# Chunk row numbers for the one-hot comparison held in a PSUM bank

A Trainium2 kernel in raw Bass, reviewed for correctness before it was run.

## The reference

~~~python
import numpy as np
import jax
import jax.numpy as jnp
def _softmax(x, axis=-1):
    return jax.nn.softmax(x, axis=axis)
def _gelu(x):
    return jax.nn.gelu(x, approximate=True)
def _silu(x):
    return jax.nn.silu(x)
def _sigmoid(x):
    return jax.nn.sigmoid(x)
def _layernorm(x, axis=-1, eps=1e-05):
    m = jnp.mean(x, axis=axis, keepdims=True)
    v = jnp.var(x, axis=axis, keepdims=True)
    return (x - m) / jnp.sqrt(v + eps)
def _scatter_add(tgt, idx, src, axis=0):
    return tgt.at[idx].add(src)
def _segment_sum(src, seg, n):
    return jax.ops.segment_sum(src, seg, n)
kernel_name = 'mk_dlrm_tower_d1_rec_r8_15f584'
def setup_inputs(seed: int=0):
    np.random.seed(seed)
    _w = jnp.asarray
    def _rec_inputs():
        import jax
        import jax.numpy as jnp
        _tk = jax.random.key(seed)
        dense_ctx = jax.random.normal(jax.random.fold_in(_tk, 190), (512, 16), jnp.float32)
        ids = jnp.stack([jax.random.randint(jax.random.fold_in(_tk, 200 + f), (512,), 0, v, jnp.int32) for f, v in enumerate([1000, 12500, 1250, 1250, 1250, 1000, 12500, 12500, 1000, 1000, 1250, 1250, 12500, 1000, 1250, 12500, 12500, 1000, 1250, 1000, 12500, 12500, 1000, 1250, 1250, 1000, 1250, 1000, 1000, 1000, 1000, 1250])], axis=1)
        tbl_0 = 0.05 * jax.random.normal(jax.random.fold_in(_tk, 500 + 0), (1000, 256), jnp.float32)
        tbl_1 = 0.05 * jax.random.normal(jax.random.fold_in(_tk, 500 + 1), (12500, 256), jnp.float32)
        tbl_2 = 0.05 * jax.random.normal(jax.random.fold_in(_tk, 500 + 2), (1250, 256), jnp.float32)
        tbl_3 = 0.05 * jax.random.normal(jax.random.fold_in(_tk, 500 + 3), (1250, 256), jnp.float32)
        tbl_4 = 0.05 * jax.random.normal(jax.random.fold_in(_tk, 500 + 4), (1250, 256), jnp.float32)
        tbl_5 = 0.05 * jax.random.normal(jax.random.fold_in(_tk, 500 + 5), (1000, 256), jnp.float32)
        tbl_6 = 0.05 * jax.random.normal(jax.random.fold_in(_tk, 500 + 6), (12500, 256), jnp.float32)
        tbl_7 = 0.05 * jax.random.normal(jax.random.fold_in(_tk, 500 + 7), (12500, 256), jnp.float32)
        tbl_8 = 0.05 * jax.random.normal(jax.random.fold_in(_tk, 500 + 8), (1000, 256), jnp.float32)
        tbl_9 = 0.05 * jax.random.normal(jax.random.fold_in(_tk, 500 + 9), (1000, 256), jnp.float32)
        tbl_10 = 0.05 * jax.random.normal(jax.random.fold_in(_tk, 500 + 10), (1250, 256), jnp.float32)
        tbl_11 = 0.05 * jax.random.normal(jax.random.fold_in(_tk, 500 + 11), (1250, 256), jnp.float32)
        tbl_12 = 0.05 * jax.random.normal(jax.random.fold_in(_tk, 500 + 12), (12500, 256), jnp.float32)
        tbl_13 = 0.05 * jax.random.normal(jax.random.fold_in(_tk, 500 + 13), (1000, 256), jnp.float32)
        tbl_14 = 0.05 * jax.random.normal(jax.random.fold_in(_tk, 500 + 14), (1250, 256), jnp.float32)
        tbl_15 = 0.05 * jax.random.normal(jax.random.fold_in(_tk, 500 + 15), (12500, 256), jnp.float32)
        tbl_16 = 0.05 * jax.random.normal(jax.random.fold_in(_tk, 500 + 16), (12500, 256), jnp.float32)
        tbl_17 = 0.05 * jax.random.normal(jax.random.fold_in(_tk, 500 + 17), (1000, 256), jnp.float32)
        tbl_18 = 0.05 * jax.random.normal(jax.random.fold_in(_tk, 500 + 18), (1250, 256), jnp.float32)
        tbl_19 = 0.05 * jax.random.normal(jax.random.fold_in(_tk, 500 + 19), (1000, 256), jnp.float32)
        tbl_20 = 0.05 * jax.random.normal(jax.random.fold_in(_tk, 500 + 20), (12500, 256), jnp.float32)
        tbl_21 = 0.05 * jax.random.normal(jax.random.fold_in(_tk, 500 + 21), (12500, 256), jnp.float32)
        tbl_22 = 0.05 * jax.random.normal(jax.random.fold_in(_tk, 500 + 22), (1000, 256), jnp.float32)
        tbl_23 = 0.05 * jax.random.normal(jax.random.fold_in(_tk, 500 + 23), (1250, 256), jnp.float32)
        tbl_24 = 0.05 * jax.random.normal(jax.random.fold_in(_tk, 500 + 24), (1250, 256), jnp.float32)
        tbl_25 = 0.05 * jax.random.normal(jax.random.fold_in(_tk, 500 + 25), (1000, 256), jnp.float32)
        tbl_26 = 0.05 * jax.random.normal(jax.random.fold_in(_tk, 500 + 26), (1250, 256), jnp.float32)
        tbl_27 = 0.05 * jax.random.normal(jax.random.fold_in(_tk, 500 + 27), (1000, 256), jnp.float32)
        tbl_28 = 0.05 * jax.random.normal(jax.random.fold_in(_tk, 500 + 28), (1000, 256), jnp.float32)
        tbl_29 = 0.05 * jax.random.normal(jax.random.fold_in(_tk, 500 + 29), (1000, 256), jnp.float32)
        tbl_30 = 0.05 * jax.random.normal(jax.random.fold_in(_tk, 500 + 30), (1000, 256), jnp.float32)
        tbl_31 = 0.05 * jax.random.normal(jax.random.fold_in(_tk, 500 + 31), (1250, 256), jnp.float32)
        _rk = jax.random.fold_in(_tk, 7)
        W_top1 = 0.0441942 * jax.random.normal(jax.random.fold_in(_tk, 801), (512, 512), jnp.float32)
        W_top2 = 0.0441942 * jax.random.normal(jax.random.fold_in(_tk, 802), (512, 256), jnp.float32)
        W_top3 = 0.0625 * jax.random.normal(jax.random.fold_in(_tk, 803), (256, 1), jnp.float32)
        b_top1 = jnp.zeros((512,), jnp.float32)
        b_top2 = jnp.zeros((256,), jnp.float32)
        return (dense_ctx, ids, tbl_0, tbl_1, tbl_2, tbl_3, tbl_4, tbl_5, tbl_6, tbl_7, tbl_8, tbl_9, tbl_10, tbl_11, tbl_12, tbl_13, tbl_14, tbl_15, tbl_16, tbl_17, tbl_18, tbl_19, tbl_20, tbl_21, tbl_22, tbl_23, tbl_24, tbl_25, tbl_26, tbl_27, tbl_28, tbl_29, tbl_30, tbl_31, W_top1, b_top1, W_top2, b_top2, W_top3)
    dense_ctx, ids, tbl_0, tbl_1, tbl_2, tbl_3, tbl_4, tbl_5, tbl_6, tbl_7, tbl_8, tbl_9, tbl_10, tbl_11, tbl_12, tbl_13, tbl_14, tbl_15, tbl_16, tbl_17, tbl_18, tbl_19, tbl_20, tbl_21, tbl_22, tbl_23, tbl_24, tbl_25, tbl_26, tbl_27, tbl_28, tbl_29, tbl_30, tbl_31, W_top1, b_top1, W_top2, b_top2, W_top3 = _rec_inputs()
    def _L0_rec_setup():
        import jax, jax.numpy as jnp
        import numpy as np
        B, N, D = (1024, 32, 256)
        key = jax.random.key(seed)
        x = jax.random.normal(key, (B, N, D), dtype=jnp.float32)
        return {'x': x}
    _L0_rec_all = _L0_rec_setup()
    _L0_rec_in = {k: v for k, v in _L0_rec_all.items() if k in ()}
    del _L0_rec_all
    return {'dense_ctx': dense_ctx, 'ids': ids, 'tbl_0': tbl_0, 'tbl_1': tbl_1, 'tbl_2': tbl_2, 'tbl_3': tbl_3, 'tbl_4': tbl_4, 'tbl_5': tbl_5, 'tbl_6': tbl_6, 'tbl_7': tbl_7, 'tbl_8': tbl_8, 'tbl_9': tbl_9, 'tbl_10': tbl_10, 'tbl_11': tbl_11, 'tbl_12': tbl_12, 'tbl_13': tbl_13, 'tbl_14': tbl_14, 'tbl_15': tbl_15, 'tbl_16': tbl_16, 'tbl_17': tbl_17, 'tbl_18': tbl_18, 'tbl_19': tbl_19, 'tbl_20': tbl_20, 'tbl_21': tbl_21, 'tbl_22': tbl_22, 'tbl_23': tbl_23, 'tbl_24': tbl_24, 'tbl_25': tbl_25, 'tbl_26': tbl_26, 'tbl_27': tbl_27, 'tbl_28': tbl_28, 'tbl_29': tbl_29, 'tbl_30': tbl_30, 'tbl_31': tbl_31, 'W_top1': W_top1, 'b_top1': b_top1, 'W_top2': W_top2, 'b_top2': b_top2, 'W_top3': W_top3}
def reference(dense_ctx, ids, tbl_0, tbl_1, tbl_2, tbl_3, tbl_4, tbl_5, tbl_6, tbl_7, tbl_8, tbl_9, tbl_10, tbl_11, tbl_12, tbl_13, tbl_14, tbl_15, tbl_16, tbl_17, tbl_18, tbl_19, tbl_20, tbl_21, tbl_22, tbl_23, tbl_24, tbl_25, tbl_26, tbl_27, tbl_28, tbl_29, tbl_30, tbl_31, W_top1, b_top1, W_top2, b_top2, W_top3):
    import jax
    import jax.numpy as jnp
    def _L0_rec_ref(x):
        import jax, jax.numpy as jnp
        import numpy as np
        B, N, D = (1024, 32, 256)
        b, n, d = x.shape
        iu, ju = jnp.triu_indices(n, k=1)
        dots = jnp.einsum('bnd,bmd->bnm', x, x)
        return dots[:, iu, ju]
    e = jnp.stack([tbl_0[ids[:, 0]], tbl_1[ids[:, 1]], tbl_2[ids[:, 2]], tbl_3[ids[:, 3]], tbl_4[ids[:, 4]], tbl_5[ids[:, 5]], tbl_6[ids[:, 6]], tbl_7[ids[:, 7]], tbl_8[ids[:, 8]], tbl_9[ids[:, 9]], tbl_10[ids[:, 10]], tbl_11[ids[:, 11]], tbl_12[ids[:, 12]], tbl_13[ids[:, 13]], tbl_14[ids[:, 14]], tbl_15[ids[:, 15]], tbl_16[ids[:, 16]], tbl_17[ids[:, 17]], tbl_18[ids[:, 18]], tbl_19[ids[:, 19]], tbl_20[ids[:, 20]], tbl_21[ids[:, 21]], tbl_22[ids[:, 22]], tbl_23[ids[:, 23]], tbl_24[ids[:, 24]], tbl_25[ids[:, 25]], tbl_26[ids[:, 26]], tbl_27[ids[:, 27]], tbl_28[ids[:, 28]], tbl_29[ids[:, 29]], tbl_30[ids[:, 30]], tbl_31[ids[:, 31]]], axis=1)
    z = _L0_rec_ref(e)
    z = z.reshape(z.shape[0], -1)
    h = jnp.concatenate([z, dense_ctx], axis=1)
    h = jnp.maximum(h @ W_top1 + b_top1, 0.0)
    h = jnp.maximum(h @ W_top2 + b_top2, 0.0)
    y = h @ W_top3
    return y
_drawn_inputs = setup_inputs
def setup_inputs(seed=0):
    import zlib
    import numpy as np
    out = dict(_drawn_inputs(seed))
    spreads = {'b_top1': (0.0, 0.1), 'b_top2': (0.0, 0.1)}
    factors = {}
    for name, (base, spread) in spreads.items():
        noise = np.random.default_rng([zlib.crc32(name.encode()), seed]).standard_normal(out[name].shape)
        drawn = base * np.exp(spread * noise) if base else spread * noise
        out[name] = jnp.asarray(drawn.astype(out[name].dtype))
    for name, factor in factors.items():
        out[name] = (out[name] * factor).astype(out[name].dtype)
    return out
~~~

## The kernel before

This version passed the check below.

~~~python
from contextlib import ExitStack
import numpy as np
import concourse.bass as bass
from concourse import mybir
F32 = mybir.dt.float32
F32R = mybir.dt.float32r
I32 = mybir.dt.int32
ALU = mybir.AluOpType
ACT = mybir.ActivationFunctionType
P = 128
Q = 32
QUADS = P // Q
N_FIELDS = 32
LOOKED_UP = 6
GATHERED = N_FIELDS - LOOKED_UP
PER_GATHER = 4
SAMPLES = P // PER_GATHER
GROUP = QUADS
GROUPS = SAMPLES // GROUP
OWN_GATHERS = GATHERED // PER_GATHER
SHARED = GATHERED % PER_GATHER
SHARERS = P // (SAMPLES * SHARED)
GATHERS = OWN_GATHERS + 1, OWN_GATHERS
FILLS = [2] * (OWN_GATHERS // 2) + [1], [2] * (OWN_GATHERS // 2)
LAST_FILLS = [2] * (OWN_GATHERS // 2 - 1) + [1, 1]
BLOCK = 128
BATCHES = BLOCK // SAMPLES
AT_ONCE = 2
JJ = N_FIELDS // QUADS
KEEP = 8
ROWS = 14
TABLES = 2
TABLE_IDS = 4
ONE_HOTS = 8
AHEAD = 4
WARM_UP = 9
FIRST_IDS = 4
LAST_QUADS = range(2), range(2, QUADS)
COPIED_BY_ACT = 0, 3
TURNED_BY_ACT = 0, 1, 3
FILLS_BEHIND = {6: (0, 1, 2), 9: (3, 4, 5), 11: (6, 7, 8), 14: (9, 10, 11), 17: (12, 13, 14), 20: (15, 16, 17),
                23: (18, 19)}
EARLY = 20
FIRST_WEIGHTS = 14
KEPT_IN = {0: (2, 3), 1: (4, 5), 2: (6, 7), 3: (8,), 4: (9,), 5: (10,), 6: (11,), 7: (12,), 8: (13,), 9: (14,),
           10: (15,)}
FILLS_IN = [1, 2, 1, 2, 2, 3, 2, 3, 3, 2, 3, 2, 3, 4, 4]
ROUNDS = len(FILLS_IN)
LAYER1_IN = {5: (0, [0, 1, 2]), 6: (0, [3, 4, 5]), 7: (0, [6, 7]), 9: (1, [0, 1, 2]), 10: (1, [3, 4, 5]),
             11: (1, [6, 7]), 12: (2, [0, 1]), 13: (2, [2, 3, 4]), 14: (2, [5, 6, 7])}
RELU1_IN = {7: 0, 11: 1, 14: 2}
LAYER2_IN = {8: 0, 12: 1}
LAYER3_IN = {9: 0, 13: 1}
FOUND_BANKS = [(2, 3), (0, 1)] * 3
PRODUCTS_FREE = 5
def build_tower(nc, table, first_ids, ids, small_tables, small_ids, dense, w1, w2, b2, w3, out):
    D = table.shape[1]
    DC = D // P
    B = out.shape[1]
    NB = B // BLOCK
    NM = NB * BATCHES
    H1, H2 = w1.shape[2], w2.shape[2]
    N1, N2 = H1 // P, H2 // P
    KR, CHUNKS = small_tables.shape[1:3]
    TWOS = LOOKED_UP * CHUNKS // 2
    NG = sum(GATHERS) * NM // SHARERS
    NF = sum(len(fills) for fills in FILLS) * NM // SHARERS + 1
    assert DC == 2 and KR == P and N_FIELDS == Q and SHARERS == 2 and KEEP % SHARERS == 0
    assert NF == EARLY + sum(FILLS_IN) and ROUNDS == NM - 1
    with ExitStack() as ctx:
        def sb(name, shape, dt=F32):
            return ctx.enter_context(nc.sbuf_tensor(name, shape, dt))
        def sem(name):
            return ctx.enter_context(nc.semaphore(name))
        first_sb = sb("first_sb", [P, CHUNKS + 2 * FIRST_IDS], I32)
        chunk_rows_sb = first_sb[:, 0:CHUNKS].bitcast(F32)
        first_gather_ids = first_sb[:, CHUNKS:].rearrange("p (h i) -> p h i", h=2)
        ids_sb = sb("ids_sb", [P, 2 * (NG - FIRST_IDS)], I32)
        gather_ids = ids_sb[:].rearrange("p (h i) -> p h i", h=2)
        row_ids = sb("row_ids", [P, NG], I32)
        ident = sb("ident", [P, P])
        small_ids_sb = sb("small_ids_sb", [KR, TABLE_IDS, B], I32)
        with nc.sbuf_tensor("low", [KR, TABLES, CHUNKS, D], F32R) as low:
            pass
        small_sb = sb("small_sb", [KR, TABLES, CHUNKS, D])
        high = sb("high", [KR, TABLES, CHUNKS, D], F32R)
        with nc.sbuf_tensor("flipped", [P, BATCHES, P], F32) as flipped, nc.sbuf_tensor("h2", [P, N2, BLOCK], F32) as h2:
            pass
        one_hot = sb("one_hot", [KR, ONE_HOTS, B], F32R)
        kept = sb("kept", [P, DC, B, LOOKED_UP])
        rows = sb("rows", [P, ROWS, D])
        xt = sb("xt", [P, KEEP, DC, SAMPLES, N_FIELDS])
        pairs = sb("pairs", [P, 2, JJ, BLOCK])
        w1_sb = sb("w1_sb", [P, JJ, H1])
        w2_sb = sb("w2_sb", [P, N1, H2])
        w3_sb = sb("w3_sb", [P, N2])
        b2_sb = sb("b2_sb", [P, N2])
        h1 = sb("h1", [P, 2, N1, BLOCK])
        y = sb("y", [1, B])
        xt_ps = [ctx.enter_context(nc.psum_tensor(f"xt_ps{n}", [P, 512], F32)) for n in range(3)]
        banks = [ctx.enter_context(nc.psum_tensor(f"bank{n}", [P, 512], F32)) for n in range(5)]
        dots_ps = [bank[:, 0:GROUPS * AT_ONCE * Q].rearrange("p (g j) -> p g j", g=GROUPS) for bank in banks[2:4]]
        l1_ps = [[bank[:, n * BLOCK:(n + 1) * BLOCK] for n in range(N1)] for bank in (banks[4], banks[0])]
        l2_ps = [banks[1][:, n * BLOCK:(n + 1) * BLOCK] for n in range(N2)]
        l3_ps = banks[1][0:1, N2 * BLOCK:(N2 + 1) * BLOCK]
        flip_ps = [bank[:, 0:P] for bank in (banks[0], banks[4], banks[0], banks[3])]
        turn_ps = [bank[:, P:2 * P] for bank in (banks[0], banks[4], banks[0], banks[3])]
        last_l2_ps = [bank[:, 0:BLOCK] for bank in (xt_ps[2], xt_ps[0])]
        last_l3_ps = xt_ps[1][0:1, 0:BLOCK]
        first_ids_in = sem("first_ids_in")
        ids_in = sem("ids_in")
        first_chunk_in = sem("first_chunk_in")
        small_in = [[sem(f"small_in{k}_{c}") for c in range(0, CHUNKS, 2)] for k in range(TABLES)]
        small_ids_in = [sem(f"small_ids_in{k}") for k in range(TABLE_IDS)]
        no_pairs_zeroed = sem("no_pairs_zeroed")
        dense_in = [sem(f"dense_in{n}") for n in range(2)]
        w1_in = sem("w1_in")
        w2_in = sem("w2_in")
        biases_in = sem("biases_in")
        ident_zeroed = sem("ident_zeroed")
        ident_set = sem("ident_set")
        ids_ready = sem("ids_ready")
        high_ready = sem("high_ready")
        low_ready = sem("low_ready")
        one_hot_ready = sem("one_hot_ready")
        chunk_used = sem("chunk_used")
        found_kept = sem("found_kept")
        last_kept_dve = sem("last_kept_dve")
        gathered = [sem(f"gathered{n}") for n in range(ROWS)]
        transposed = sem("transposed")
        xt_act = sem("xt_act")
        xt_dve = sem("xt_dve")
        kept_act = sem("kept_act")
        kept_dve = sem("kept_dve")
        dots_half_done = sem("dots_half_done")
        dots_done = sem("dots_done")
        moved_act = sem("moved_act")
        moved_dve = sem("moved_dve")
        l1_done = sem("l1_done")
        h1_ready = sem("h1_ready")
        flip_done = sem("flip_done")
        flip_copied_act = sem("flip_copied_act")
        flip_copied_dve = sem("flip_copied_dve")
        turned = sem("turned")
        last_h1_act = sem("last_h1_act")
        last_h1_dve = sem("last_h1_dve")
        l2_done = sem("l2_done")
        h2_ready = sem("h2_ready")
        l3_done = sem("l3_done")
        y_ready = sem("y_ready")
        stored = sem("stored")
        def fills_of(n):
            return FILLS[n % SHARERS] if n < NM - 1 else LAST_FILLS
        def first_fill(n):
            return sum(len(fills_of(m)) for m in range(n))
        def batch_fill(f):
            n = next(m for m in range(NM) if f < first_fill(m + 1))
            return n, f - first_fill(n)
        def fill_gathers(f):
            n, u = batch_fill(f)
            first = sum(GATHERS[m % SHARERS] for m in range(n)) + sum(fills_of(n)[:u])
            return range(first, first + fills_of(n)[u])
        def by_dve(f):
            return f >= EARLY and f % 3 == 0 or f == NF - 1
        def moved_fills(f):
            on_dve = sum(by_dve(g) for g in range(f + 1))
            return f + 1 - on_dve, on_dve
        def shared(f):
            n, u = batch_fill(f)
            return n % SHARERS == 0 and u == len(FILLS[0]) - 1
        def shared_places(f):
            return xt_ps[f % 3][:, 0:DC * P].rearrange("d (b c r) -> d c b r", b=SHARERS, c=DC)
        def fill_parts(f):
            n, u = batch_fill(f)
            if shared(f):
                to = xt[:, n % KEEP:n % KEEP + SHARERS, :, :, GATHERED - SHARED:GATHERED]
                return (to.rearrange("d b c s f -> d (b c s) f"),
                        xt_ps[f % 3][:, 0:DC * P].rearrange("d (r f) -> d r f", f=SHARED))
            at, fields = PER_GATHER * sum(fills_of(n)[:u]), PER_GATHER * fills_of(n)[u]
            to = xt[:, n % KEEP, :, :, at:at + fields]
            bank = xt_ps[f % 3][:, 0:DC * SAMPLES * fields]
            return (to.rearrange("d c s (t f) -> d (c s) t f", f=PER_GATHER),
                    bank.rearrange("d (t r f) -> d r t f", r=DC * SAMPLES, f=PER_GATHER))
        def kept_parts(n):
            return (xt[:, n % KEEP, :, :, GATHERED:], kept[:, :, n * SAMPLES:(n + 1) * SAMPLES, :])
        def highs(two):
            return two + 2
        def kept_before(k, d):
            uses = [DC * e + c for e in range(k) for c in range(DC) if FOUND_BANKS[e][c] == FOUND_BANKS[k][d]]
            return uses[-1] + 1 if uses else 0
        def kept_of(tables):
            return DC * tables
        def fills_in(r):
            return range(EARLY + sum(FILLS_IN[:r]), EARLY + sum(FILLS_IN[:r + 1]))
        def round_of(f):
            return next(r for r in range(ROUNDS) if f in fills_in(r))
        def moves(n, s):
            b, at = divmod(n * SAMPLES, BLOCK)
            for q in range(QUADS):
                skip = int(q == 0)
                to = pairs[Q * q:Q * (q + 1), b % 2, skip:, at + s * GROUPS:at + (s + 1) * GROUPS]
                column = s % AT_ONCE * Q + q * JJ
                source = dots_ps[n % 2][Q * s:Q * (s + 1), :, column + skip:column + JJ]
                yield to, source.rearrange("i g j -> i j g")
        def turned_parts(m):
            return (h1[:, (NB - 1) % 2, :, m * SAMPLES:(m + 1) * SAMPLES],
                    turn_ps[m].rearrange("p (k m) -> p k m", k=N1))
        def dve_quads(n):
            return range(3) if n < NM - 2 else LAST_QUADS[0]
        def act_quads(n):
            return range(len(dve_quads(n)), QUADS)
        block = ctx.enter_context(nc.Block())
        @block.sync
        def _(sp):
            sp.dma_start(first_sb[:], first_ids).then_inc(first_ids_in, 16)
            def load_dense(b):
                sp.dma_start(pairs[0:dense.shape[0], b % 2, 0, :],
                             dense[:, b * BLOCK:(b + 1) * BLOCK]).then_inc(dense_in[b % 2], 16)
            for k in range(LOOKED_UP):
                if k >= TABLE_IDS:
                    sp.wait_ge(one_hot_ready, (k - TABLE_IDS + 1) * CHUNKS)
                if k:
                    sp.dma_start(small_ids_sb[:, k % TABLE_IDS, :], small_ids[:, k, :].to_broadcast([KR, B])
                                 ).then_inc(small_ids_in[k % TABLE_IDS], 16)
                for c in range(0, CHUNKS, 2):
                    if k >= TABLES:
                        sp.wait_ge(chunk_used, (k - TABLES) * CHUNKS + c + 2)
                    first = c
                    if k == 0 and c == 0:
                        sp.dma_start(small_sb[:, 0, 0, :], small_tables[0][:, 0, :]).then_inc(first_chunk_in, 16)
                        first = 1
                    sp.dma_start(small_sb[:, k % TABLES, first:c + 2, :],
                                 small_tables[k][:, first:c + 2, :]).then_inc(small_in[k % TABLES][c // 2], 16)
                    if k == 0 and c == 0:
                        sp.dma_start(ids_sb[:], ids).then_inc(ids_in, 16)
                if k == 1:
                    for to, source in ((b2_sb, b2), (w3_sb, w3)):
                        sp.dma_start(to[:], source).then_inc(biases_in, 16)
                    sp.wait_ge(no_pairs_zeroed, 1)
                    load_dense(0)
                    load_dense(1)
            for j in range(JJ):
                sp.wait_ge(transposed, FIRST_WEIGHTS + j)
                sp.dma_start(w1_sb[:, j, :], w1[:, j, :]).then_inc(w1_in, 16)
            sp.dma_start(w2_sb[:], w2).then_inc(w2_in, 16)
            for b in range(2, NB):
                sp.wait_ge(l1_done, N1 * (b - 1))
                load_dense(b)
            sp.wait_ge(y_ready, NB)
            sp.dma_start(out, y[:]).then_inc(stored, 16)
            sp.wait_ge(stored, 16)
        @block.gpsimd
        def _(pool):
            nc.gpsimd.memset(ident[:], 0.0).then_inc(ident_zeroed, 1)
            pool.wait_ge(ident_zeroed, 1)
            nc.gpsimd.affine_select(out=ident[:], in_=ident[:], compare_op=ALU.not_equal, fill=1.0, base=0,
                                    pattern=[[-1, P]], channel_multiplier=1).then_inc(ident_set, 1)
            pool.wait_ge(ids_ready, 1)
            for f in range(NF):
                if fill_gathers(f)[-1] >= ROWS:
                    e = next(e for e in range(f) if fill_gathers(f)[-1] - ROWS in fill_gathers(e))
                    pool.wait_ge(transposed, e + 1)
                    if e >= EARLY:
                        pool.wait_ge(dots_half_done, round_of(e) + 2)
                for i in fill_gathers(f):
                    if i == FIRST_IDS:
                        pool.wait_ge(ids_ready, 2)
                    nc.gpsimd.indirect_dma_start(
                        rows[:, i % ROWS, :], None, table, bass.IndirectOffsetOnAxis(ap=row_ids[:, i:i + 1], axis=0)
                    ).then_inc(gathered[i % ROWS], 16)
        @block.vector
        def _(dve):
            nc.vector.memset(pairs[0:Q, :, 0, :], 0.0).then_inc(no_pairs_zeroed, 1)
            dve.wait_ge(first_ids_in, 16)
            nc.vector.tensor_tensor(row_ids[:, 0:FIRST_IDS], first_gather_ids[:, 0, :], first_gather_ids[:, 1, :],
                                    ALU.add).then_inc(ids_ready, 1)
            def prepare(two):
                i = 2 * two
                k, c = divmod(i, CHUNKS)
                if c == 0:
                    dve.wait_ge(small_ids_in[k % TABLE_IDS], 16 * (k // TABLE_IDS + 1))
                if i >= ONE_HOTS:
                    dve.wait_ge(chunk_used, i - ONE_HOTS + 2)
                nc.vector.tensor_tensor(one_hot[:, i % ONE_HOTS:i % ONE_HOTS + 2, :],
                                        small_ids_sb[:, k % TABLE_IDS:k % TABLE_IDS + 1, :].to_broadcast([KR, 2, B]),
                                        chunk_rows_sb[:, c:c + 2].unsqueeze(2).to_broadcast([KR, 2, B]),
                                        ALU.is_equal).then_inc(one_hot_ready, 2)
                dve.wait_ge(high_ready, highs(two))
                k %= TABLES
                nc.vector.tensor_tensor(low[:, k, c:c + 2, :], small_sb[:, k, c:c + 2, :],
                                        high[:, k, c:c + 2, :], ALU.subtract).then_inc(low_ready, 1)
            def take_xt(f):
                if by_dve(f):
                    dve.wait_ge(transposed, f + 1)
                    nc.vector.tensor_copy(*fill_parts(f)).then_inc(xt_dve, 1)
            def take_kept(n):
                if n % 2:
                    dve.wait_ge(found_kept, kept_of(LOOKED_UP) - 1)
                    dve.wait_ge(last_kept_dve, 1)
                    if n >= KEEP:
                        dve.wait_ge(dots_done, n - KEEP + 1)
                    nc.vector.tensor_copy(*kept_parts(n)).then_inc(kept_dve, 1)
            def move(n):
                dve.wait_ge(dots_done, n + 1)
                if n % BATCHES == 0 and n // BATCHES >= 2:
                    dve.wait_ge(l1_done, N1 * (n // BATCHES - 1))
                for s in dve_quads(n):
                    for to, source in moves(n, s):
                        done = nc.vector.tensor_copy(to, source)
                done.then_inc(moved_dve, 1)
            def copy_flipped(m):
                dve.wait_ge(flip_done, m + 1)
                nc.vector.tensor_copy(flipped[:, m, :], flip_ps[m]).then_inc(flip_copied_dve, 1)
            for two in range(TWOS):
                prepare(two)
                if two == 0:
                    dve.wait_ge(ids_in, 16)
                    nc.vector.tensor_tensor(row_ids[:, FIRST_IDS:], gather_ids[:, 0, :], gather_ids[:, 1, :],
                                            ALU.add).then_inc(ids_ready, 1)
            dve.wait_ge(chunk_used, LOOKED_UP * CHUNKS)
            nc.vector.tensor_copy(kept[:, DC - 1, :, LOOKED_UP - 1], banks[FOUND_BANKS[LOOKED_UP - 1][DC - 1]][:]
                                  ).then_inc(last_kept_dve, 1)
            take_kept(1)
            for r in range(ROUNDS):
                if r:
                    move(r - 1)
                for n in KEPT_IN.get(r, ()):
                    take_kept(n)
                for f in fills_in(r):
                    if f == NF - 2:
                        move(NM - 2)
                        dve.wait_ge(biases_in, 32)
                        dve.wait_ge(l2_done, (NB - 1) * N2)
                        for k in range(N2):
                            nc.vector.tensor_scalar(h2[:, k, :], l2_ps[k], b2_sb[:, k:k + 1], 0.0,
                                                    ALU.add, ALU.max).then_inc(h2_ready, 1)
                        copy_flipped(1)
                    take_xt(f)
            move(NM - 1)
            copy_flipped(2)
            dve.wait_ge(turned, 3)
            nc.vector.tensor_scalar(*turned_parts(2), 0.0, None, ALU.max).then_inc(last_h1_dve, 1)
            dve.wait_ge(l2_done, NB * N2)
            nc.vector.tensor_scalar(h2[:, N2 - 1, :], last_l2_ps[N2 - 1], b2_sb[:, N2 - 1:N2], 0.0,
                                    ALU.add, ALU.max).then_inc(h2_ready, 1)
        @block.scalar
        def _(act):
            act.dma_start(small_ids_sb[:, 0, :], small_ids[:, 0, :].to_broadcast([KR, B])).then_inc(small_ids_in[0], 16)
            def prepare(two):
                if two == 0:
                    act.wait_ge(first_chunk_in, 16)
                    nc.scalar.copy(high[:, 0, 0, :], small_sb[:, 0, 0, :]).then_inc(high_ready, 1)
                    act.wait_ge(small_in[0][0], 16)
                    nc.scalar.copy(high[:, 0, 1, :], small_sb[:, 0, 1, :]).then_inc(high_ready, 1)
                elif two < TWOS:
                    k, c = divmod(2 * two, CHUNKS)
                    act.wait_ge(small_in[k % TABLES][c // 2], 16 * (k // TABLES + 1))
                    k %= TABLES
                    nc.scalar.copy(high[:, k, c:c + 2, :], small_sb[:, k, c:c + 2, :]).then_inc(high_ready, 1)
            def keep_found(two):
                if 2 * (two + 1) % CHUNKS == 0:
                    k = 2 * two // CHUNKS
                    act.wait_ge(chunk_used, (k + 1) * CHUNKS)
                    for c in range(DC if k < LOOKED_UP - 1 else DC - 1):
                        nc.scalar.copy(kept[:, c, :, k], banks[FOUND_BANKS[k][c]][:]).then_inc(found_kept, 1)
            def take_xt(f):
                if not by_dve(f):
                    act.wait_ge(transposed, f + 1)
                    nc.scalar.copy(*fill_parts(f)).then_inc(xt_act, 1)
            def take_kept(n):
                if n % 2 == 0:
                    act.wait_ge(found_kept, kept_of(LOOKED_UP) - 1)
                    act.wait_ge(last_kept_dve, 1)
                    if n >= KEEP:
                        act.wait_ge(dots_done, n - KEEP + 1)
                    nc.scalar.copy(*kept_parts(n)).then_inc(kept_act, 1)
            def move(n):
                act.wait_ge(dots_done, n + 1)
                if n % BATCHES == 0 and n // BATCHES >= 2:
                    act.wait_ge(l1_done, N1 * (n // BATCHES - 1))
                for s in act_quads(n):
                    for to, source in moves(n, s):
                        done = nc.scalar.copy(to, source)
                done.then_inc(moved_act, 1)
            def relu1(b, of):
                act.wait_ge(l1_done, (b + 1) * N1)
                if b >= 2:
                    act.wait_ge(l2_done, (b - 1) * N2)
                nc.scalar.activation(h1[:, b % 2], of, ACT.Relu).then_inc(h1_ready, 1)
            def copy_flipped(m):
                act.wait_ge(flip_done, m + 1)
                nc.scalar.copy(flipped[:, m, :], flip_ps[m]).then_inc(flip_copied_act, 1)
            def relu_turned(m):
                act.wait_ge(turned, m + 1)
                nc.scalar.activation(*turned_parts(m), ACT.Relu).then_inc(last_h1_act, 1)
            def relu2(b, of, chunks):
                act.wait_ge(l2_done, b * N2 + chunks[-1] + 1)
                for k in chunks:
                    nc.scalar.activation(h2[:, k, :], of[k], ACT.Relu, bias=b2_sb[:, k:k + 1]).then_inc(h2_ready, 1)
            def keep_y(b, of):
                act.wait_ge(l3_done, b + 1)
                nc.scalar.copy(y[:, b * BLOCK:(b + 1) * BLOCK], of).then_inc(y_ready, 1)
            for two in range(AHEAD):
                prepare(two)
            for two in range(TWOS):
                prepare(two + AHEAD)
                keep_found(two)
                if two == TWOS - 1:
                    take_kept(0)
                for f in FILLS_BEHIND.get(two, ()):
                    take_xt(f)
            act.wait_ge(biases_in, 32)
            for r in range(ROUNDS):
                if r:
                    move(r - 1)
                for n in KEPT_IN.get(r, ()):
                    take_kept(n)
                if r in LAYER2_IN:
                    relu2(LAYER2_IN[r], l2_ps, range(N2))
                if r in LAYER3_IN:
                    keep_y(LAYER3_IN[r], l3_ps)
                if r in RELU1_IN:
                    b = RELU1_IN[r]
                    relu1(b, banks[4 if b % 2 == 0 else 0][:].rearrange("p (k m) -> p k m", k=N1))
                for f in fills_in(r):
                    if f == NF - 2:
                        move(NM - 2)
                        copy_flipped(0)
                        relu_turned(0)
                    take_xt(f)
            move(NM - 1)
            copy_flipped(3)
            keep_y(NB - 2, l3_ps)
            relu_turned(1)
            relu_turned(3)
            relu2(NB - 1, last_l2_ps, range(N2 - 1))
            keep_y(NB - 1, last_l3_ps)
        @block.tensor
        def _(pe):
            def look_up(two):
                k = 2 * two // CHUNKS
                for part in (high, low):
                    for i in range(2 * two, 2 * two + 2):
                        c = i % CHUNKS
                        if part is high:
                            pe.wait_ge(one_hot_ready, i + 1)
                        if part is high and i < 2:
                            pe.wait_ge(high_ready, i + 1)
                        elif i % 2 == 0:
                            pe.wait_ge(*((high_ready, highs(two)) if part is high else (low_ready, two + 1)))
                        for d in range(DC):
                            if c == 0 and part is high and kept_before(k, d):
                                pe.wait_ge(found_kept, kept_before(k, d))
                            last = nc.tensor.matmul(
                                banks[FOUND_BANKS[k][d]][:], part[:, k % TABLES, c, d * P:(d + 1) * P],
                                one_hot[:, i % ONE_HOTS, :],
                                start=(c == 0 and part is high), stop=(c == CHUNKS - 1 and part is low))
                        if part is low:
                            last.then_inc(chunk_used, 1)
            def fill(f):
                if f >= 3:
                    on_act, on_dve = moved_fills(f - 3)
                    if by_dve(f - 3):
                        pe.wait_ge(xt_dve, on_dve)
                    else:
                        pe.wait_ge(xt_act, on_act)
                for t, i in enumerate(fill_gathers(f)):
                    pe.wait_ge(gathered[i % ROWS], 16 * (i // ROWS + 1))
                    for c in range(DC):
                        at = (DC * t + c) * P
                        to = shared_places(f)[:, c] if shared(f) else xt_ps[f % 3][:, at:at + P]
                        last = nc.tensor.transpose(to, rows[:, i % ROWS, c * P:(c + 1) * P], ident[:])
                last.then_inc(transposed, 1)
            def dots(half):
                n, h = divmod(half, 2)
                groups = range(h * GROUPS // 2, (h + 1) * GROUPS // 2)
                if half == 0:
                    pe.wait_ge(found_kept, kept_of(PRODUCTS_FREE))
                if groups[0] == 0:
                    on_act, on_dve = moved_fills(first_fill(n + 1) - 1)
                    pe.wait_ge(xt_act, on_act)
                    if on_dve:
                        pe.wait_ge(xt_dve, on_dve)
                    if n % 2:
                        pe.wait_ge(kept_dve, n // 2 + 1)
                    else:
                        pe.wait_ge(kept_act, n // 2 + 1)
                    if n >= 2:
                        pe.wait_ge(moved_act, n - 1)
                        pe.wait_ge(moved_dve, n - 1)
                for g in groups:
                    for c in range(DC):
                        for s in range(0, GROUP, AT_ONCE):
                            at = g * GROUP + s
                            x = xt[:, n % KEEP, c, at:at + AT_ONCE, :].rearrange("d s f -> d (s f)")
                            quads = slice(s * Q, (s + AT_ONCE) * Q)
                            done = nc.tensor.matmul(dots_ps[n % 2][quads, g, :], x, x,
                                                    start=(c == 0), stop=(c == DC - 1))
                done.then_inc(dots_half_done if h == 0 else dots_done, 1)
            def layer1(b, n, columns, to):
                for j in columns:
                    done = nc.tensor.matmul(to, w1_sb[:, j, n * P:(n + 1) * P], pairs[:, b % 2, j, :],
                                            start=(j == 0), stop=(j == JJ - 1))
                if columns[-1] == JJ - 1:
                    done.then_inc(l1_done, 1)
            def pairs_complete(b):
                pe.wait_ge(moved_dve, BATCHES * (b + 1))
                pe.wait_ge(moved_act, BATCHES * (b + 1))
                pe.wait_ge(dense_in[b % 2], 16 * (b // 2 + 1))
            def flip(m):
                b = NB - 1
                moved = BATCHES * b + m + 1
                pe.wait_ge(moved_dve, moved)
                pe.wait_ge(moved_act, moved)
                if m == 0:
                    pe.wait_ge(dense_in[b % 2], 16 * (b // 2 + 1))
                    pe.wait_ge(h1_ready, b - 1)
                elif m == 1:
                    pe.wait_ge(h1_ready, b)
                elif m == 2:
                    pe.wait_ge(last_h1_act, 1)
                for j in range(JJ):
                    for q in range(QUADS):
                        done = nc.tensor.matmul(flip_ps[m][Q * q:Q * (q + 1), :],
                                                pairs[:, b % 2, j, m * SAMPLES:(m + 1) * SAMPLES],
                                                w1_sb[:, j, q * P:(q + 1) * P], start=(j == 0), stop=(j == JJ - 1))
                done.then_inc(flip_done, 1)
            def turn(m):
                if m in COPIED_BY_ACT:
                    pe.wait_ge(flip_copied_act, COPIED_BY_ACT.index(m) + 1)
                else:
                    pe.wait_ge(flip_copied_dve, m)
                nc.tensor.transpose(turn_ps[m], flipped[:, m, :], ident[:]).then_inc(turned, 1)
            def layer1_half(b, i):
                if i == 0:
                    pairs_complete(b)
                    if b == 0:
                        pe.wait_ge(w1_in, 16 * JJ)
                    if b == 1:
                        pe.wait_ge(found_kept, kept_of(LOOKED_UP) - 1)
                        pe.wait_ge(last_kept_dve, 1)
                    if b >= 2:
                        pe.wait_ge(h1_ready, b - 1)
                layer1(b, i // 2, range(i % 2 * JJ // 2, (i % 2 + 1) * JJ // 2), l1_ps[b % 2][i // 2])
            def layer2(b, n, k, to):
                done = nc.tensor.matmul(to[n], w2_sb[:, k, n * P:(n + 1) * P], h1[:, b % 2, k, :],
                                        start=(k == 0), stop=(k == N1 - 1))
                if k == N1 - 1:
                    done.then_inc(l2_done, 1)
            def layer3(b, to):
                pe.wait_ge(h2_ready, N2 * (b + 1))
                for k in range(N2):
                    last = nc.tensor.matmul(to, w3_sb[:, k:k + 1], h2[:, k, :], start=(k == 0), stop=(k == N2 - 1))
                last.then_inc(l3_done, 1)
            pe.wait_ge(ident_set, 1)
            def layer2_of(b):
                pe.wait_ge(h1_ready, b + 1)
                if b:
                    pe.wait_ge(y_ready, b)
                else:
                    pe.wait_ge(w2_in, 16)
                    pe.wait_ge(found_kept, kept_of(LOOKED_UP) - 1)
                    pe.wait_ge(last_kept_dve, 1)
                for n in range(N2):
                    for k in range(N1):
                        layer2(b, n, k, l2_ps)
            for _ in range(WARM_UP):
                nc.tensor.matmul(xt_ps[0][:, 0:P], ident[:], ident[:], start=True, stop=True)
            for two in range(TWOS):
                look_up(two)
                for f in FILLS_BEHIND.get(two, ()):
                    fill(f)
            for r in range(ROUNDS):
                dots(2 * r)
                dots(2 * r + 1)
                if r in LAYER2_IN:
                    layer2_of(LAYER2_IN[r])
                if r in LAYER3_IN:
                    layer3(LAYER3_IN[r], l3_ps)
                if r in LAYER1_IN:
                    b, halves = LAYER1_IN[r]
                    for i in halves:
                        layer1_half(b, i)
                for f in fills_in(r):
                    if f == NF - 2:
                        flip(0)
                        layer2_of(NB - 2)
                        flip(1)
                        turn(0)
                    fill(f)
            for half in (2 * NM - 2, 2 * NM - 1):
                dots(half)
            flip(2)
            flip(3)
            layer3(NB - 2, l3_ps)
            for m in range(1, BATCHES):
                turn(m)
            pe.wait_ge(last_h1_act, len(TURNED_BY_ACT))
            pe.wait_ge(last_h1_dve, BATCHES - len(TURNED_BY_ACT))
            for n in range(N2):
                for k in range(N1):
                    layer2(NB - 1, n, k, last_l2_ps)
            layer3(NB - 1, last_l3_ps)
def kernel(**inputs):
    import concourse.bacc as bacc
    from concourse.bass_utils import run_bass_kernel_spmd
    a = {k: np.asarray(v) for k, v in inputs.items()}
    ids, dense = a["ids"], a["dense_ctx"]
    B, F = ids.shape
    nb, nm = B // BLOCK, B // SAMPLES
    tables = [a[f"tbl_{f}"] for f in range(F)]
    by_size = sorted(range(F), key=lambda f: -tables[f].shape[0])
    order = sorted(by_size[:GATHERED]) + sorted(by_size[GATHERED:])
    looked_up = order[GATHERED:]
    samples = np.arange(B).reshape(nm, GROUP, GROUPS).transpose(0, 2, 1).reshape(nm, SAMPLES)
    ids_m = ids[samples]
    gathered = order[:GATHERED]
    first_row = np.cumsum([0] + [tables[f].shape[0] for f in gathered[:-1]]).astype(np.int32)
    places = [(m, t * PER_GATHER) for m in range(nm) for t in range(GATHERS[m % SHARERS])]
    per_gather = np.stack([ids_m[m:m + (1 if t < GATHERED - SHARED else SHARERS)][..., gathered[t:t + PER_GATHER]].reshape(P)
                           for m, t in places], axis=1)
    base = np.stack([np.resize(first_row[t:t + PER_GATHER], P) for m, t in places], axis=1)
    chunks = 8
    n_rows = tables[looked_up[0]].shape[0]
    kr = P
    assert n_rows <= kr * chunks and all(tables[f].shape[0] == n_rows for f in looked_up)
    filled = [np.pad(tables[f], ((0, kr * chunks - n_rows), (0, 0))) for f in looked_up]
    chunk_rows = np.arange(kr * chunks, dtype=np.float32).reshape(kr, chunks)
    W1 = a["W_top1"]
    H1 = W1.shape[1]
    row_of = np.zeros((F, F), np.int64)
    iu, ju = np.triu_indices(F, k=1)
    row_of[iu, ju] = row_of[ju, iu] = np.arange(len(iu))
    i, j = np.nonzero(np.triu(np.ones((F, F), np.int64), k=1))
    w1 = np.zeros((QUADS, Q, JJ, H1), W1.dtype)
    w1[j // JJ, i, j % JJ] = W1[row_of[np.array(order)[i], np.array(order)[j]]]
    w1[0, 0:dense.shape[1], 0] = W1[len(iu):]
    w1[0, dense.shape[1], 0] = a["b_top1"]
    arrays = {
        "table": np.concatenate([tables[f] for f in gathered], axis=0),
        "first_ids": np.concatenate([chunk_rows.view(np.int32), per_gather[:, :FIRST_IDS], base[:, :FIRST_IDS]], axis=1),
        "ids": np.concatenate([per_gather[:, FIRST_IDS:], base[:, FIRST_IDS:]], axis=1),
        "small_tables": np.stack([t.reshape(kr, chunks, -1) for t in filled]),
        "small_ids": ids_m[:, :, looked_up].reshape(B, LOOKED_UP).T[None],
        "dense": np.concatenate([dense.T, np.ones((1, B), dense.dtype)]),
        "w1": w1.reshape(P, JJ, H1),
        "w2": a["W_top2"].reshape(H1 // P, P, -1).transpose(1, 0, 2),
        "b2": a["b_top2"].reshape(-1, P).T,
        "w3": a["W_top3"].reshape(-1, P).T,
    }
    arrays = {k: np.ascontiguousarray(v) for k, v in arrays.items()}
    nc = bacc.Bacc("TRN2", target_bir_lowering=False, num_devices=1)
    args = [nc.dram_tensor(k, v.shape, mybir.dt.from_np(v.dtype), kind="ExternalInput").ap() for k, v in arrays.items()]
    args.append(nc.dram_tensor("out", (1, B), F32, kind="ExternalOutput").ap())
    build_tower(nc, *args)
    got = run_bass_kernel_spmd(nc, [arrays], core_ids=[0]).results[0]["out"]
    return got.reshape(B, 1)
~~~

## The change

The vector engine builds the one-hot matrices by comparing broadcast ids with the row numbers of each chunk, and both operands used to come from SBUF. The change copies the eight row numbers per partition once into the start of `banks[4]`, which is idle until layer 1. `prepare` then reads them from there, so the comparison has only one SBUF input. That keeps the comparison off the SBUF read interface VectorE shares with GpSimd while GpSimd is issuing the gathers.

~~~diff
--- before.py
+++ after.py
@@ -104,8 +104,9 @@
         l2_ps = [banks[1][:, n * BLOCK:(n + 1) * BLOCK] for n in range(N2)]
         l3_ps = banks[1][0:1, N2 * BLOCK:(N2 + 1) * BLOCK]
         flip_ps = [bank[:, 0:P] for bank in (banks[0], banks[4], banks[0], banks[3])]
         turn_ps = [bank[:, P:2 * P] for bank in (banks[0], banks[4], banks[0], banks[3])]
+        chunk_rows_ps = banks[4][:, 0:CHUNKS]
         last_l2_ps = [bank[:, 0:BLOCK] for bank in (xt_ps[2], xt_ps[0])]
         last_l3_ps = xt_ps[1][0:1, 0:BLOCK]
         first_ids_in = sem("first_ids_in")
         ids_in = sem("ids_in")
@@ -273,8 +274,9 @@
             nc.vector.memset(pairs[0:Q, :, 0, :], 0.0).then_inc(no_pairs_zeroed, 1)
             dve.wait_ge(first_ids_in, 16)
             nc.vector.tensor_tensor(row_ids[:, 0:FIRST_IDS], first_gather_ids[:, 0, :], first_gather_ids[:, 1, :],
                                     ALU.add).then_inc(ids_ready, 1)
+            nc.vector.tensor_copy(chunk_rows_ps, chunk_rows_sb)
             def prepare(two):
                 i = 2 * two
                 k, c = divmod(i, CHUNKS)
                 if c == 0:
@@ -282,9 +284,9 @@
                 if i >= ONE_HOTS:
                     dve.wait_ge(chunk_used, i - ONE_HOTS + 2)
                 nc.vector.tensor_tensor(one_hot[:, i % ONE_HOTS:i % ONE_HOTS + 2, :],
                                         small_ids_sb[:, k % TABLE_IDS:k % TABLE_IDS + 1, :].to_broadcast([KR, 2, B]),
-                                        chunk_rows_sb[:, c:c + 2].unsqueeze(2).to_broadcast([KR, 2, B]),
+                                        chunk_rows_ps[:, c:c + 2].unsqueeze(2).to_broadcast([KR, 2, B]),
                                         ALU.is_equal).then_inc(one_hot_ready, 2)
                 dve.wait_ge(high_ready, highs(two))
                 k %= TABLES
                 nc.vector.tensor_tensor(low[:, k, c:c + 2, :], small_sb[:, k, c:c + 2, :],
~~~

## The check

The check is the build for the chip, then a run in the instruction-level simulator with its race detector on. The run must end, and the outputs must be finite and agree with the reference within bounds. The ways it can end:

A. it passes
B. a data race: two accesses to the same memory (SBUF, PSUM or DRAM) that nothing orders, a PSUM bank conflict among them
C. a semaphore race: a wait that different increments can meet, or an increment or clear that is not ordered with a wait and can change what the wait sees
D. deadlock or hang: instructions wait on each other for ever, whether the build finds the cycle, the simulator stops, or the run times out
E. NaN or inf turns up in an output or on the way
F. wrong values: finite, but they differ from the reference by more than the check allows
G. a read of memory that was never written or still holds another tile's data, or an access out of bounds
H. the build refuses the kernel: no space, an operand or instruction that the hardware rules do not allow, or a check of the builder such as low-precision accumulation
I. the chip stops the program with an error

## The review, before the run

The change adds one writer, `nc.vector.tensor_copy(chunk_rows_ps, chunk_rows_sb)`, and moves one operand of the 24 `is_equal` instructions in `prepare` to `chunk_rows_ps`. Everything else keeps its order.

**Write then read of `chunk_rows_ps` on VectorE (least trusted).** The copy has no `then_inc`. The next VectorE instruction is the `is_equal` of `prepare(0)`, which reads columns 0 and 1 of what the copy wrote.

The only wait between them is `dve.wait_ge(small_ids_in[k % TABLE_IDS], 16 * (k // TABLE_IDS + 1))`, that is `small_ids_in[0] >= 16`. That semaphore is raised by the ACT queue's DMA, issued at the start of the kernel, and says nothing about the copy. The earlier wait on `first_ids_in` covers the copy's source, not its result.

Program order on VectorE does not cover this. The Trainium skill's page "VectorE: DVE Perf Modes" says the drain between two Vector instructions does not make a same-engine read-after-write safe: consecutive instructions without a semaphore were measured reading stale data.

The kernel itself follows that rule elsewhere:
- Pool waits on `ident_zeroed` between its own `memset` and `affine_select`.
- ACT waits on its own `found_kept` before reading `kept`.
- VectorE waits on its own `last_kept_dve` in `take_kept`.

No other place was found where VectorE reads its own output without an ordering wait.

The later trips do not repair it. For `two` = 1 to 3 the waits are on `high_ready`, raised by ACT from DMA data alone. The first wait that depends on VectorE progress is `chunk_used >= 2` at `two` = 4 (i = 8, `ONE_HOTS` = 8), through `one_hot_ready` and PE. So the first four comparisons lack the edge, and the first has no Vector instruction in between. The id DMA may well land late enough to give right values, but a race detector goes by ordering, not by luck of timing.

**`banks[4]` against other engines.** Lookups use banks 0 to 3 (`FOUND_BANKS`), warm-up and fills use `xt_ps`, and dots use banks 2 and 3. PE first writes bank 4 in `layer1_half(0, 0)` in round 5. By then PE has waited for `one_hot_ready` up to 48, so all 24 reads are done. ACT reads bank 4 in `relu1` after `l1_done`. No cross-engine bank conflict was found.

**PSUM contents.** Layer 1 and `flip(1)` open their groups with `start=(j == 0)`, so the leftover row numbers are overwritten rather than accumulated.

**Source data.** `chunk_rows_sb` comes in with `first_sb`, and `dve.wait_ge(first_ids_in, 16)` precedes the copy.

**Shape and dtype.** The copy is [128, 8] fp32 to [128, 8] fp32, a 4-byte PSUM write. `chunk_rows_ps[:, c:c + 2]` with c in 0, 2, 4, 6 stays inside. `CHUNKS` is defined before the slice. The zero-step broadcast has the same form as before.

**Operand rules.** The comparison has one PSUM input and one SBUF input, within the limit of one PSUM tensor input. All operands start at partition 0.

**Space.** No new tensor is allocated: three `xt_ps` plus five `banks` are still eight banks.

**Semaphore counts.** No increment or wait was added. `one_hot_ready` still reaches 24 × 2 = 48, `ids_ready` 2 and `low_ready` 24. No new deadlock or semaphore race follows.

**Numerics.** Row numbers 0 to 1023 are exact in fp32, and a copy through PSUM leaves them unchanged.

If the detector treated VectorE as strictly ordered with itself, nothing else here would fail. The explicit self-waits in this kernel speak against that.

Chances: A 12%, B 82%, C 1%, D 1%, E 0.5%, F 1%, G 1%, H 1%, I 0.5%.

Forecast: B

## The result

The version failed with a data race.

~~~text
RaceCondition: Single-core race (core 0)
READ(bank4) without proper synchronization with prior op WRITE(bank4) which is DVE instruction #3, but this READ is only synchronized with DVE instructions through #0.
Prior Instruction I-537 : DVE TensorCopy out=[dt.float32@bank4_set:[[512, 128], [1, 8]]] in=[dt.float32@first_sb_set:[[16, 128], [1, 8]]] 
Current Instruction I-539 : DVE TensorTensor out=[dt.float32r@one_hot_set:[[4096, 128], [1, 1024]]] in=[dt.int32@small_ids_sb_set:[[2048, 128], [0, 2], [1, 512]], dt.float32@bank4_set:[[512, 128], [1, 2], [0, 512]]] op=AluOpType.is_equal  update:S[one_hot_ready]+=2
~~~

## The repair

A later version passed the same check. Against the failing version:

~~~diff
--- before.py
+++ after.py
@@ -120,6 +120,7 @@
         biases_in = sem("biases_in")
         ident_zeroed = sem("ident_zeroed")
         ident_set = sem("ident_set")
+        chunk_rows_placed = sem("chunk_rows_placed")
         ids_ready = sem("ids_ready")
         high_ready = sem("high_ready")
         low_ready = sem("low_ready")
@@ -275,7 +276,8 @@
             dve.wait_ge(first_ids_in, 16)
             nc.vector.tensor_tensor(row_ids[:, 0:FIRST_IDS], first_gather_ids[:, 0, :], first_gather_ids[:, 1, :],
                                     ALU.add).then_inc(ids_ready, 1)
-            nc.vector.tensor_copy(chunk_rows_ps, chunk_rows_sb)
+            nc.vector.tensor_copy(chunk_rows_ps, chunk_rows_sb).then_inc(chunk_rows_placed, 1)
+            dve.wait_ge(chunk_rows_placed, 1)
             def prepare(two):
                 i = 2 * two
                 k, c = divmod(i, CHUNKS)
~~~

## Which parts matter

Each of these was run through the same check:

- only the part of the repair at lines 123 to 123 (from `ids_ready = sem("ids_ready")`) of the failing version: failed with a data race, as before

## Why

The fault is a read-after-write on VectorE with no completion edge. The added line `nc.vector.tensor_copy(chunk_rows_ps, chunk_rows_sb)` writes the first eight columns of `banks[4]` and raises no semaphore. The comparison in `prepare` then reads them through `chunk_rows_ps[:, c:c + 2].unsqueeze(2).to_broadcast([KR, 2, B])`.

In code order VectorE has three instructions before the first `prepare`: the `memset` of `pairs`, the add into `row_ids[:, 0:FIRST_IDS]`, and the copy. The copy is the third, which fits the message's "DVE instruction #3". The next data instruction is the `is_equal` of `prepare(0)`. The only thing between them is the wait on `small_ids_in[0]`. The printed numbers I-537 and I-539, one apart from adjacent, fit that reading. The access patterns fit too: the copy writes `[[512, 128], [1, 8]]` and the comparison reads `[[512, 128], [1, 2], [0, 512]]` of the same bank.

Before that read VectorE has passed two waits. `dve.wait_ge(first_ids_in, 16)` is met by a DMA of the SP queue. The wait on `small_ids_in[0]` is met by the first DMA of the ACT queue, which itself waits for nothing. Neither depends on any VectorE instruction. So the comparison is "only synchronized with DVE instructions through #0", that is, with none of the three. The detector does not take program order on one engine as an order between a write and a later read.

The version before the change could not show this. There the operand was `chunk_rows_sb`, which a DMA fills, and `first_ids_in` orders that DMA with every comparison. Moving the operand made VectorE both producer and consumer, and for this operand the old wait then covered the source of the copy but not its result.

By the code the edge is missing for `two` = 0 to 3. At `two` = 4, i is 8, and `dve.wait_ge(chunk_used, i - ONE_HOTS + 2)` waits for 2. PE raises that only after it has waited for `one_hot_ready`, so from there on VectorE's own progress is covered. The message shows one pair and does not show the others.

The repair has three parts that form one edge. The copy gets `.then_inc(chunk_rows_placed, 1)`, and `dve.wait_ge(chunk_rows_placed, 1)` holds VectorE until the copy has completed. The wait stands before the loop over `two`, so it covers all 24 comparisons. One increment meets one wait of 1. This is a cure, because the read cannot start before the write has ended.

The declaration `chunk_rows_placed = sem("chunk_rows_placed")` only supplies the semaphore. Run alone, it failed with a data race, as before. The increment alone and the wait alone were not run. By the code, an increment that nobody waits for orders nothing, and a wait that nobody increments for would never be met. No line of the repair is unrelated.

The runs do not settle whether the simulator's values were right at the moment of the race. They also do not settle whether the move to PSUM gains any time.

## On a chip

It could do harm: the Trainium skill's page "VectorE: DVE Perf Modes" reports stale same-engine reads measured on trn2 between consecutive Vector instructions without a semaphore, and here stale row numbers would spoil the one-hot matrices of the first two chunks of the first looked-up table. No case with exactly this PSUM copy and read is reported there. If the DMA behind `small_ids_in[0]` lands after the copy has ended, the values would come out right by timing alone, which nothing shown settles.

## The review in hindsight

The review was right in letter and place. The deciding step was to ask of each wait between the copy and the first `is_equal` who increments it. It found only `small_ids_in[0] >= 16`, "raised by the ACT queue's DMA", which "says nothing about the copy". It also separated the wait that covers the copy's source from one that would cover its result.

The second useful step was to test the assumption that one engine is ordered with itself. Besides the page it cites, the review used the kernel's own habits for that: the waits on `ident_zeroed`, `found_kept` and `last_kept_dve`, each by the engine that raises it. The message, with its "through #0", confirms that reading.

Its count that the first four comparisons lack the edge follows from `ONE_HOTS` = 8, but the run names only one pair. No real flaw in the review shows against the result.

## What to carry to other kernels

When an operand moves from a buffer filled by DMA to one filled by the consuming engine itself, look for a new completion edge, because the old DMA wait orders the source of the copy and not its result. For every wait between producer and consumer, ask which instruction increments its semaphore. If none depends on the producer's completion, no semaphore orders the read, even on the same engine. In raw code a `then_inc` on the producer needs a matching wait before the first read, and declaring the semaphore by itself changes nothing.
